# A change to a kernel

A Trainium2 kernel in raw Bass. Each change is traced through the code before it is run; then its result is given, and at the end why.

## The inputs

The reference program's inputs, by name, type and shape:

~~~text
x: float32 [625, 512]
src: int32 [20625]
dst: int32 [20625]
edge_type_4: int32 [20625]
edge_weight: float32 [20625]
L0_gnn_W_self: float32 [512, 512]
L0_gnn_b_self: float32 [512]
L0_gnn_W_rel: float32 [4, 512, 512]
L0_gnn_b_rel: float32 [4, 512]
L0_gnn_ln1_g: float32 [512]
L0_gnn_ln1_b: float32 [512]
L0_gnn_ln2_g: float32 [512]
L0_gnn_ln2_b: float32 [512]
L0_gnn_W_ffn1: float32 [512, 1024]
L0_gnn_b_ffn1: float32 [1024]
L0_gnn_W_ffn2: float32 [1024, 512]
L0_gnn_b_ffn2: float32 [512]
~~~

## The kernel

This version passes the check below. Parts that the changes do not touch are left out, as marked.

~~~python
from contextlib import ExitStack
import concourse.bass as bass
from concourse import mybir
F32 = mybir.dt.float32
F32R = mybir.dt.float32r
F16 = mybir.dt.float16
I32 = mybir.dt.int32
ALU = mybir.AluOpType
ACT = mybir.ActivationFunctionType
AX = mybir.AxisListType
P = 128
LO_SCALE = 4096.0
EPS = 1e-5
def gnn_layer(nc, x, src, dst, etype, ew, W_self, b_self, W_rel, b_rel, ln1_g, ln1_b, ln2_g, ln2_b,
              W1, b1, W2, b2, out):
    N, D = x.shape
    E = src.shape[0]
    R = W_rel.shape[0]
    F = W1.shape[1]
    KD = D // P
    KF = F // P
    NT = -(-N // P)
    NP = NT * P
    ROWS = [min(P, N - c * P) for c in range(NT)]
    EK = N // 5
    ET = E // EK
    EG = 3
    EP = ET // EG
    BW = 16
    BC = BW * R
    NB = NP // BW
    HB = 4
    HC = HB * BC
    HD = HB * BW
    NQ = NB // HB
    SL = 6
    RING = 2 * SL
    assert EK * ET == E and EG * EP == ET and R * EK <= 512
    UC = 1024
    FG = [(0, 3 * P), (3 * P, NP - 3 * P)]
    base = nc.sbuf_base + (-nc.sbuf_base) % 64
    def sb(name, shape, dt, kb):
        return nc.alloc_sbuf_tensor_at(name, shape, dt, offset=base + int(kb * 1024))
# ... lines 44 to 47 left out
    x1T_hi = sb("x1T_hi", [P, KD, NP], F32R, 64)
    x1T_lo = sb("x1T_lo", [P, KD, NP], F32R, 74)
# ... lines 50 to 52 left out
    AT_hi = sb("AT_hi", [P, 2, NT, HC], F32R, 102)
    AT_lo = sb("AT_lo", [P, 2, NT, HC], F32R, 112)
    A32 = sb("A32", [P, NT, HC], F32, 122)
    G_hi = sb("G_hi", [P, KD, R, P], F32R, 127)
    G_lo = sb("G_lo", [P, KD, R, P], F32R, 135)
    h32 = sb("h32", [P, NT, D], F32, 127)
    hT = [sb("hT0", [P, 2, KD, P], F32R, 122), sb("hT1", [P, 2, KD, P], F32R, 137)]
    h_hi = sb("h_hi", [P, NT, D], F32R, 143)
    h_lo = sb("h_lo", [P, NT, D], F32R, 153)
    x1 = sb("x1", [P, NT, D], F32, 163)
    bself_bc = sb("bself_bc", [P, D], F32, 173)
    g1_bc = sb("g1_bc", [P, D], F32, 175)
    b1_bc = sb("b1_bc", [P, D], F32, 177)
    stage = sb("stage", [P, 3, UC], F32, 179)
    fields = sb("fields", [P, 4, ET], F32, 191)
# ... lines 68 to 71 left out
    ones = sb("ones", [P, P], F32, 195.75)
# ... lines 73 to 80 left out
    f_i32 = sb("f_i32", [P, NB + 8], I32, 206.5)
# ... lines 82 to 84 left out
    TF = sb("TF", [EP, 4, EG * EK], F32, 108)
    w16 = sb("w16", [EP, EG * EK], F16, 114)
    iota_blk = sb("iota_blk", [P, NB], F32, 115)
    ind = sb("ind", [EP, EG, NB], F32, 115.25)
    ov = sb("ov", [EP, EG, NB], F32, 116)
    uu = sb("uu", [EP, EG, NB], F32, 116.5)
    u2 = sb("u2", [EP, EG, NB], F32, 117)
    vv = sb("vv", [EP, EG, NB], F32, 117.5)
    fcol = sb("fcol", [P, NB], F32, 118)
# ... lines 94 to 106 left out
    stats = small[:, 0:30].rearrange("p (c s) -> p c s", s=6)
    mv = small[:, 30:40].rearrange("p (c s) -> p c s", s=2)
    rstd = small[:, 40:45]
    nmr = small[:, 45:50]
# ... lines 111 to 113 left out
    dmin = small[0:EP, 65:65 + EG]
    dmax = small[0:EP, 68:68 + EG]
    dminm = small[0:EP, 71:71 + EG]
    negt = small[0:EP, 132:132 + EG]
    vsum = small[0:EP, 135:136]
# ... lines 119 to 130 left out
    psA = nc.alloc_psum_tensor("psA", [P, NT, 512], F32)
    psG = nc.alloc_psum_tensor("psG", [P, 2, 512], F32)
    psX = nc.alloc_psum_tensor("psX", [P, 512], F32)
    psGk = psG[:, :, :].rearrange("p b (k n) -> p (b k) n", k=2)
    ctx = ExitStack()
    with ctx:
        def sem(name):
            return ctx.enter_context(nc.semaphore(name))
        dst_in = sem("dst_in")
        edges_in = sem("edges_in")
        x_in = [sem(f"x_in{c}") for c in range(NT)]
        consts_in = sem("consts_in")
        stage_in = [sem(f"stage_in{i}") for i in range(3)]
# ... lines 144 to 151 left out
        first_in = sem("first_in")
        eT = sem("eT")
        find = sem("find")
        fcnt = sem("fcnt")
        viol = sem("viol")
        vcnt = sem("vcnt")
        regs_in = sem("regs_in")
        xstat = sem("xstat")
        xrstd = sem("xrstd")
        xnmr = sem("xnmr")
        h_act = sem("h_act")
        h_los = sem("h_los")
        h_bs = sem("h_bs")
        w_hi = sem("w_hi")
        w_lo = sem("w_lo")
        w1_lo = sem("w1_lo")
        hT_ps = sem("hT_ps")
        hT_a = sem("hT_a")
        hT_b = sem("hT_b")
        self_ps = sem("self_ps")
        turned = sem("turned")
        xpad = sem("xpad")
# ... lines 174 to 221 left out
        units = []
# ... lines 223 to 229 left out
        U_SELF, U_REL = 2, 2 + 2 * R
        for k in range(KD):
            units.append((W1[k * P:(k + 1) * P, :], W1_hi[:, k, :], W1_lo[:, k, :]))
        U_W1 = U_REL + KD
# ... lines 234 to 236 left out
        NU = len(units)
        def stage_view(u):
            v = stage[:, u % 3, :]
            return v if U_REL <= u < U_W1 else v.rearrange("p (k n) -> p k n", k=2)
        def split(u):
            if u < U_REL:
                return w_lo, u + 1
            return (w1_lo, u - U_REL + 1) if u < U_W1 else (w_lo, u + 1 - KD)
        def f32(ap):
            return ap.bitcast(F32)
        def self_bank(c):
            return [psX[:, :], psG[:, 1, :]][c % 2]
        def ybank(c):
            return [psG[:, 0, :], psG[:, 1, :], psX[:, :]][c % 3]
        def low_part(eng, u):
            eng.wait_ge(w_hi, u + 1)
            done = split(u)[0]
            eng.tensor_tensor(units[u][2], stage_view(u), f32(units[u][1]), ALU.subtract).then_inc(done, 1)
        def ln1_pool(c):
            g, pool, m = nc.gpsimd, nc.gpsimd, ROWS[c]
            pool.wait_ge(ln1_v, c + 1)
            g.tensor_scalar(ve1[0:m], mv1[0:m, 1:2], EPS, None, ALU.add).then_inc(ln1_s, 1)
            pool.wait_ge(ln1_s, 2 * c + 1)
            g.tensor_tensor(rs1[0:m], ve1[0:m], mhalf[0:m, 0:1], ALU.pow).then_inc(ln1_r, 1)
            pool.wait_ge(xhat_in, c + 1)
            g.tensor_tensor(tbuf[0:m, :], tbuf[0:m, :], g1_bc[0:m, :], ALU.mult).then_inc(ln1_s, 1)
            pool.wait_ge(ln1_s, 2 * c + 2)
            g.tensor_tensor(x1[0:m, c, :], tbuf[0:m, :], b1_bc[0:m, :], ALU.add).then_inc(x1_in, 1)
        def ln1_act(c):
            a, m = nc.scalar, ROWS[c]
            a.wait_ge(ln1_n, c + 1)
            a.activation(tbuf[0:m, :], tbuf[0:m, :], ACT.Identity, scale=rs1[0:m], bias=nm1[0:m]).then_inc(xhat_in, 1)
        def turn_act(c):
            a, m = nc.scalar, ROWS[c]
            a.wait_ge(xT_ps, c + 1)
            a.copy(x1T_hi[:, :, c * P:c * P + m],
                   psX[:, :].rearrange("p (k m) -> p k m", k=KD)[:, :, 0:m]).then_inc(xT_a, 1)
        @block.sync
        def _(sp):
            sp.dma_start(raw[:, 1, :], dst.rearrange("(p e) -> p e", p=EP)).then_inc(dst_in, 16)
            sp.dma_start(raw[:, 2, :], etype.rearrange("(p e) -> p e", p=EP)).then_inc(edges_in, 16)
            for c in range(NT):
                sp.dma_start(h32[0:ROWS[c], c, :], x[c * P:c * P + ROWS[c], :]).then_inc(x_in[c], 16)
                if c == 0:
                    for u in range(3):
                        sp.dma_start(stage_view(u), units[u][0]).then_inc(stage_in[u % 3], 16)
            for u in range(3, NU):
                sp.wait_ge(*split(u - 3))
                sp.dma_start(stage_view(u), units[u][0]).then_inc(stage_in[u % 3], 16)
            sp.wait_ge(W_ps, NT)
            for c in range(NT):
                sp.dma_start(x_again[0:ROWS[c], c, :], x[c * P:c * P + ROWS[c], :]).then_inc(late_in, 16)
            for buf, v in ((g2_bc, ln2_g), (b2_bc, ln2_b), (bf2_bc, b2)):
                sp.dma_start(buf[:, :], v.rearrange("(a d) -> a d", a=1).broadcast_to([P, D])).then_inc(late_in, 16)
            for c in range(NT):
                sp.wait_ge(y_out, c + 1)
                sp.dma_start(out[c * P:c * P + ROWS[c], :], ybuf[0:ROWS[c], c % 2, :]).then_inc(out_done[c % 2], 16)
            for i in range(2):
                sp.wait_ge(out_done[i], 16 * len(range(i, NT, 2)))
        @block.gpsimd
        def _(pool):
            chain = [0]
            def link(ins):
                chain[0] += 1
                ins.then_inc(pchain, 1)
                pool.wait_ge(pchain, chain[0])
            g = nc.gpsimd
            g.iota(iota_src[:, :], [[1, NP]], base=0, channel_multiplier=0, allow_small_or_imprecise_dtypes=True)
# ... lines 305 to 319 left out
            g.memset(zeros[:, :], 0.0).then_inc(iotas, 1)
            pool.wait_ge(xstat, NT)
            link(g.tensor_scalar(var_e, mv[:, :, 1], EPS, None, ALU.add))
            g.tensor_tensor(rstd, var_e, mhalf, ALU.pow).then_inc(xrstd, 1)
            for u in range(U_SELF):
                low_part(pool, u)
            pool.wait_ge(consts_in, 16 * 5)
            for c in range(NT):
                m = ROWS[c]
                pool.wait_ge(h_act, 2 * (c + 1))
                g.tensor_tensor(x1[0:m, c, :], h32[0:m, c, :], bself_bc[0:m, :], ALU.add).then_inc(h_bs, 1)
                g.tensor_tensor(h_lo[0:m, c, :], h32[0:m, c, :], f32(h_hi[0:m, c, :]), ALU.subtract).then_inc(h_los, 1)
            for u in range(U_SELF, U_REL):
                low_part(pool, u)
            for q in range(NQ):
                pool.wait_ge(A_ev, q + 1)
                if q >= 1:
                    pool.wait_ge(D_ps, q)
                link(g.tensor_tensor(A_sum[:, :], A32[:, 0, :], A32[:, 1, :], ALU.add))
                for s in range(2, NT):
                    i = g.tensor_tensor(A_sum[:, :], A_sum[:, :], A32[:, s, :], ALU.add)
# ... lines 341 to 345 left out
            ln1_pool(NT - 1)
            pool.wait_ge(W_ps, NT)
            for u in range(U_W1, NU):
                low_part(pool, u)
            pool.wait_ge(late_in, 16 * (NT + 3))
            for c in range(NT):
                m = ROWS[c]
                pool.wait_ge(xT_ps, c + 1)
                g.tensor_tensor(x_again[0:m, c, :], x_again[0:m, c, :], b2_bc[0:m, :], ALU.add)
                g.tensor_tensor(x1[0:m, c, :], x1[0:m, c, :], bf2_bc[0:m, :], ALU.add).then_inc(x1b, 1)
            for c in range(NT):
                m, b = ROWS[c], c % 2
                pool.wait_ge(ln2_v, c + 1)
                link(g.tensor_scalar(ve2[0:m, b:b + 1], mv2[0:m, b, 1:2], EPS, None, ALU.add))
                g.tensor_tensor(rs2[0:m, b:b + 1], ve2[0:m, b:b + 1], mhalf[0:m, 0:1], ALU.pow).then_inc(ln2_r, 1)
        @block.scalar
        def _(act):
            a = nc.scalar
            act.dma_start(raw[:, 3, :], ew.bitcast(I32).rearrange("(p e) -> p e", p=EP)).then_inc(edges_in, 16)
            act.dma_start(raw[:, 0, :], src.rearrange("(p e) -> p e", p=EP)).then_inc(edges_in, 16)
            for buf, v in ((bself_bc, b_self), (g1_bc, ln1_g), (b1_bc, ln1_b)):
                act.dma_start(buf[:, :], v.rearrange("(a d) -> a d", a=1).broadcast_to([P, D])).then_inc(consts_in, 16)
            act.dma_start(brel_sb[:, :], b_rel).then_inc(consts_in, 16)
            with nc.allow_non_contiguous_dma("bias by partition"):
                act.dma_start(bf1, b1.rearrange("(f p) -> p f", p=P)).then_inc(consts_in, 16)
            def high_part(u):
                act.wait_ge(stage_in[u % 3], 16 * (u // 3 + 1))
                if u == U_REL:
                    act.wait_ge(blk_used, NB)
                if u == U_W1:
                    act.wait_ge(G_ps, NQ)
                a.copy(units[u][1], stage_view(u)).then_inc(w_hi, 1)
            act.wait_ge(edges_in, 16 * 3)
            a.copy(w16[:, :], raw[:, 3, :].bitcast(F32)).then_inc(w_high_in, 1)
            act.wait_ge(w_high_in, 1)
            a.copy(TF[:, 2, :], w16[:, :]).then_inc(w_high_in, 1)
            a.copy(TF[:, 0, :], raw[:, 0, :]).then_inc(srcs, 1)
            high_part(0)
            high_part(1)
            act.wait_ge(xnmr, 1)
            for c in range(NT):
                m = ROWS[c]
                a.activation(h_hi[0:m, c, :], h32[0:m, c, :], ACT.Relu, scale=rstd[0:m, c:c + 1],
                             bias=nmr[0:m, c:c + 1]).then_inc(h_act, 1)
                act.wait_ge(h_act, 2 * c + 1)
                a.activation(h32[0:m, c, :], h32[0:m, c, :], ACT.Relu, scale=rstd[0:m, c:c + 1],
                             bias=nmr[0:m, c:c + 1]).then_inc(h_act, 1)
            for c in range(NT):
                m = ROWS[c]
                if c >= 1:
                    high_part(2 * c)
                    high_part(2 * c + 1)
                act.wait_ge(hT_ps, c + 1)
                if c >= 2:
                    act.wait_ge(self_ps, c - 1)
                a.copy(hT[c % 2][:, 0, :, 0:m],
                       psG[:, 0, :].rearrange("p (k m) -> p k m", k=KD)[:, :, 0:m]).then_inc(hT_a, 1)
            def A_low_weights(q):
                act.wait_ge(A_ps, q + 1)
                if q == 0:
                    act.wait_ge(self_ps, NT)
                if q >= 1:
                    act.wait_ge(A_s, q)
                    act.wait_ge(AT_b, q)
                a.mul(A32[:, :, :], psA[:, :, HC:2 * HC], 1.0 / LO_SCALE).then_inc(A_lo_ev, 1)
            def A_high(q):
                act.wait_ge(A_ev, q + 1)
                if q >= 2:
                    act.wait_ge(G_ps, q - 1)
                a.copy(AT_hi[:, q % 2, :, :], A32[:, :, :]).then_inc(AT_a, 1)
            def G_high(q):
                act.wait_ge(G_ps, q + 1)
                if q == 0:
                    act.wait_ge(h_bs, NT)
                    act.wait_ge(h_los, NT)
                    act.wait_ge(hT_ps, NT)
                if q % 2 == 0 and q >= 2:
                    act.wait_ge(W_ps, q // 2)
                h = q % 2
                a.copy(G_hi[:, :, :, h * HD:(h + 1) * HD],
                       psGk.rearrange("p k (d r) -> p k r d", r=R)).then_inc(G_a, 1)
            A_low_weights(0)
            A_high(0)
            for q in range(NQ):
# ... lines 430 to 436 left out
                else:
                    G_high(q)
                    if q + 1 < NQ:
                        A_low_weights(q + 1)
                        A_high(q + 1)
            for u in range(U_REL, U_W1):
                high_part(u)
            ln1_act(NT - 1)
            turn_act(NT - 1)
            for u in range(U_W1, NU):
                high_part(u)
            i = 0
            for g0, n in FG:
                for f in range(KF):
                    act.wait_ge(U_ps, i + 1)
                    if i >= 2:
                        act.wait_ge(U_b, i - 1)
                    a.activation(u32[:, i % 2, 0:n], psA[:, i % NT, 0:n], ACT.Gelu,
                                 bias=bf1[:, f:f + 1]).then_inc(U_g, 1)
                    i += 1
            for c in range(NT):
                m, b = ROWS[c], c % 2
                act.wait_ge(ln2_n, c + 1)
                a.activation(t2buf[0:m, b, :], t2buf[0:m, b, :], ACT.Identity, scale=rs2[0:m, b:b + 1],
                             bias=nm2[0:m, b:b + 1]).then_inc(y_hat, 1)
        @block.vector
        def _(dve):
            v = nc.vector
            chain = [0]
            def link(ins):
                chain[0] += 1
                ins.then_inc(dchain, 1)
                dve.wait_ge(dchain, chain[0])
            v.memset(small[:, 0:45], 0.0)
            dve.wait_ge(dst_in, 16)
            dst_t = raw[:, 1, :].rearrange("p (g e) -> p g e", g=EG)
            link(v.tensor_reduce(dmax, dst_t, AX.X, ALU.max))
            dve.wait_ge(iotas, 1)
            blk3 = iota_blk[0:EP, :].unsqueeze(1).broadcast_to([EP, EG, NB])
            v.tensor_tensor(ind[:, :, :], blk3, dmax.unsqueeze(2).broadcast_to([EP, EG, NB]), ALU.is_gt).then_inc(find, 1)
            v.tensor_reduce(dmin, dst_t, AX.X, ALU.min)
            dve.wait_ge(fcnt, 1)
            link(v.tensor_scalar(fcol[:, :], psX[:, 0:NB], float(ET - SL), None, ALU.min))
            v.tensor_copy(f_i32[:, 0:NB], fcol[:, :]).then_inc(first_in, 1)
            for c in range(NT):
                m = ROWS[c]
                dve.wait_ge(x_in[c], 16)
                link(v.bn_stats(stats[0:m, c, :], h32[0:m, c, :]))
                v.bn_aggr(mv[0:m, c, :], stats[0:m, c, :]).then_inc(xstat, 1)
            dve.wait_ge(edges_in, 16 * 3)
            v.scalar_tensor_tensor(out=TF[:, 1, :], in0=raw[:, 1, :], scalar=float(R), in1=raw[:, 2, :],
                                   op0=ALU.mult, op1=ALU.add)
            dve.wait_ge(w_high_in, 2)
            link(v.tensor_tensor(TF[:, 3, :], raw[:, 3, :].bitcast(F32), TF[:, 2, :], ALU.subtract))
            v.tensor_scalar(TF[:, 3, :], TF[:, 3, :], LO_SCALE, None, ALU.mult).then_inc(efields, 1)
            dve.wait_ge(xrstd, 1)
            v.scalar_tensor_tensor(out=nmr, in0=mv[:, :, 0], scalar=-1.0, in1=rstd, op0=ALU.mult,
                                   op1=ALU.mult).then_inc(xnmr, 1)
            dve.wait_ge(eT, 1)
            for b in range(2):
                i = v.tensor_copy(
                    fields[0:EK, 2 * b:2 * b + 2, :].rearrange("e f (p g) -> e f g p", g=EG),
                    psG[0:EK, b, 0:2 * ET].rearrange("e (f g p) -> e f g p", f=2, g=EG))
                i.then_inc(turned, 1)
            def count_misses():
                link(v.tensor_scalar(dminm, dmin, float(-BW), None, ALU.add))
                link(v.tensor_tensor(ov[:, :, :], blk3, dminm.unsqueeze(2).broadcast_to([EP, EG, NB]), ALU.is_gt))
                v.tensor_tensor(ov[:, :, :], ov[:, :, :], ind[:, :, :], ALU.is_gt)
                link(v.tensor_tensor(uu[:, :, :], fcol[0:EP, :].unsqueeze(1).broadcast_to([EP, EG, NB]),
                                     negt.unsqueeze(2).broadcast_to([EP, EG, NB]), ALU.add))
                link(v.scalar_tensor_tensor(out=u2[:, :, :], in0=uu[:, :, :], scalar=float(SL - 1), in1=uu[:, :, :],
                                            op0=ALU.add, op1=ALU.mult))
                link(v.scalar_tensor_tensor(out=vv[:, :, :], in0=u2[:, :, :], scalar=1.0, in1=ov[:, :, :],
                                            op0=ALU.is_gt, op1=ALU.mult))
                v.tensor_reduce(vsum, vv[:, :, :], AX.XY, ALU.add).then_inc(viol, 1)
            def pick(b, first):
                v.tensor_tensor(slot[0:EK, b % 2, :, :], fields[0:EK, :, bass.ds(first, SL)],
                                key_off[0:EK, b, :].unsqueeze(2).broadcast_to([EK, 4, SL]), ALU.subtract).then_inc(gath, 1)
            def build(b):
                dve.wait_ge(gath, b + 1)
                f = slot[0:EK, b % 2, :, :]
                v.tensor_tensor(keq[0:EK, :, :], iota_key[0:EK, :].unsqueeze(1).broadcast_to([EK, SL, BC]),
                                f[:, 1, :].unsqueeze(2).broadcast_to([EK, SL, BC]), ALU.is_equal).then_inc(keq_in, 1)
                if b >= 2:
                    dve.wait_ge(blk_used, b - 1)
                s0 = (b % 2) * SL
                for j in range(SL):
                    v.tensor_scalar(onehot[0:EK, s0 + j, :], iota_src[0:EK, :], f[:, 0, j:j + 1], None, ALU.is_equal)
                dve.wait_ge(keq_in, b + 1)
                v.tensor_tensor(wkey[0:EK, s0:s0 + SL, :].rearrange("e s (h n) -> e s h n", h=2),
                                keq[0:EK, :, :].unsqueeze(2).broadcast_to([EK, SL, 2, BC]),
                                f[:, 2:4, :].rearrange("e h s -> e s h").unsqueeze(3).broadcast_to([EK, SL, 2, BC]),
                                ALU.mult).then_inc(blk_in, 1)
            def low_A(q):
                dve.wait_ge(AT_a, q + 1)
                if q >= 2:
                    dve.wait_ge(G_ps, q - 1)
                v.tensor_tensor(AT_lo[:, q % 2, :, :], A32[:, :, :], f32(AT_hi[:, q % 2, :, :]),
                                ALU.subtract).then_inc(AT_b, 1)
            def firsts(q):
                return [dve.value_load(f_i32[0:1, HB * q + i:HB * q + i + 1], min_val=0, max_val=ET - SL)
                        for i in range(HB)]
            def evac_A(q):
                dve.wait_ge(A_lo_ev, q + 1)
                v.tensor_tensor(A32[:, :, :], psA[:, :, 0:HC], A32[:, :, :], ALU.add).then_inc(A_ev, 1)
            def evac_G(q):
                h = q % 2
                dve.wait_ge(G_a, q + 1)
                v.tensor_tensor(G_lo[:, :, :, h * HD:(h + 1) * HD], psGk.rearrange("p k (d r) -> p k r d", r=R),
                                f32(G_hi[:, :, :, h * HD:(h + 1) * HD]), ALU.subtract).then_inc(G_b, 1)
            def evac_D(q):
                h = q % 2
                dve.wait_ge(D_ps, q + 1)
                if q % 2 == 0 and q >= 2:
                    dve.wait_ge(W_ps, q // 2)
                v.tensor_tensor(dm[:, :], psX[0:R, 0:HC], mask_r[:, :], ALU.mult).then_inc(D_m, 1)
                dve.wait_ge(D_m, q + 1)
                v.tensor_reduce(D4[:, h * HD:(h + 1) * HD], dm[:, :].rearrange("k (d r) -> k d r", r=R),
                                AX.X, ALU.add).then_inc(D_ev, 1)
            def inv_deg(c):
                m = ROWS[c]
                dve.wait_ge(deg_ps, c + 1)
                v.tensor_scalar(rdeg[0:m, c:c + 1], psG[0:m, 0, 0:1], 1.0, None, ALU.max).then_inc(deg_m, 1)
                dve.wait_ge(deg_m, c + 1)
                v.reciprocal(rdeg[0:m, c:c + 1], rdeg[0:m, c:c + 1]).then_inc(deg_ev, 1)
            def ln1_a(c):
                m = ROWS[c]
                dve.wait_ge(W_ps, c + 1)
                dve.wait_ge(deg_ev, c + 1)
                if c >= 1:
                    dve.wait_ge(x1_in, c)
                v.scalar_tensor_tensor(out=tbuf[0:m, :], in0=psX[0:m, :], scalar=rdeg[0:m, c:c + 1],
                                       in1=x1[0:m, c, :], op0=ALU.mult, op1=ALU.add).then_inc(t_out, 1)
                dve.wait_ge(t_out, 2 * c + 1)
                v.bn_stats(st1[0:m], tbuf[0:m, :]).then_inc(t_out, 1)
                dve.wait_ge(t_out, 2 * c + 2)
                v.bn_aggr(mv1[0:m], st1[0:m]).then_inc(ln1_v, 1)
            def ln1_b_(c):
                m = ROWS[c]
                dve.wait_ge(ln1_r, c + 1)
                v.scalar_tensor_tensor(out=nm1[0:m], in0=mv1[0:m, 0:1], scalar=-1.0, in1=rs1[0:m],
                                       op0=ALU.mult, op1=ALU.mult).then_inc(ln1_n, 1)
            def turn_low(c):
                m = ROWS[c]
                dve.wait_ge(xT_a, c + 1)
                v.tensor_tensor(x1T_lo[:, :, c * P:c * P + m],
                                psX[:, :].rearrange("p (k m) -> p k m", k=KD)[:, :, 0:m],
                                f32(x1T_hi[:, :, c * P:c * P + m]), ALU.subtract).then_inc(xT_b, 1)
            def general(q):
                with dve.If(flag > 0):
                    dve.wait_ge(blk_used, HB * (q + 1))
                    with dve.Fori(0, ET) as t:
                        v.tensor_copy(gslot[0:EK, :], fields[0:EK, :, bass.ds(t, 1)].squeeze(2)).then_inc(gen_m, 1)
                        dve.wait_ge(gen_m, t * 2 + (q * ET * 2 + 1))
                        v.tensor_scalar(gslot[0:EK, 1:2], gslot[0:EK, 1:2], float(q * HC), None,
                                        ALU.subtract).then_inc(gen_m, 1)
                        dve.wait_ge(gen_m, t * 2 + (q * ET * 2 + 2))
                        v.tensor_scalar(onehot[0:EK, 0, :], iota_src[0:EK, :], gslot[0:EK, 0:1], None, ALU.is_equal)
                        for part in range(2):
                            i = v.tensor_scalar(gkey[0:EK, part * HC:(part + 1) * HC], iota_src[0:EK, 0:HC],
                                                gslot[0:EK, 1:2], gslot[0:EK, 2 + part:3 + part],
                                                ALU.is_equal, ALU.mult)
                        i.then_inc(gen_in, 1)
                        dve.wait_ge(gen_used, t + (q * ET + 1))
            dve.wait_ge(first_in, 1)
            r = firsts(0)
            def self_low(c):
                m = ROWS[c]
                dve.wait_ge(hT_a, c + 1)
                v.tensor_tensor(hT[c % 2][:, 1, :, 0:m], psG[:, 0, :].rearrange("p (k m) -> p k m", k=KD)[:, :, 0:m],
                                f32(hT[c % 2][:, 0, :, 0:m]), ALU.subtract).then_inc(hT_b, 1)
            def self_add(c):
                m = ROWS[c]
                dve.wait_ge(self_ps, c + 1)
                dve.wait_ge(h_bs, c + 1)
                v.tensor_tensor(x1[0:m, c, :], self_bank(c)[0:m], x1[0:m, c, :], ALU.add).then_inc(self_ev, 1)
            def next_block(b):
                pick(b, r[b % HB])
                build(b)
            dve.wait_ge(turned, 2)
            next_block(0)
            next_block(1)
            count_misses()
            dve.wait_ge(vcnt, 1)
            v.tensor_copy(f_i32[:, NB:NB + 1], psX[:, 64:65]).then_inc(regs_in, 1)
            self_low(0)
            self_low(1)
            next_block(2)
            self_add(0)
            self_low(2)
            self_add(1)
            self_low(3)
            next_block(3)
            dve.wait_ge(regs_in, 1)
            flag = dve.value_load(f_i32[0:1, NB:NB + 1], min_val=0, max_val=1 << 20)
            self_add(2)
            self_low(4)
            self_add(3)
            self_add(4)
            v.memset(f32(x1T_hi[:, :, N:NP]), 0.0)
            v.memset(f32(x1T_lo[:, :, N:NP]), 0.0).then_inc(xpad, 1)
            general(0)
            r = firsts(1)
            next_block(HB)
            evac_A(0)
            next_block(HB + 1)
            low_A(0)
            next_block(HB + 2)
            next_block(HB + 3)
            general(1)
            for q in range(NQ):
                c, b = q // 2, HB * (q + 2)
                after, more = q + 1 < NQ, q + 2 < NQ
                if more:
# ... lines 651 to 692 left out
            for c in range(NT):
# ... lines 694 to 697 left out
                link(v.bn_stats(st2[0:m, b, :], t2buf[0:m, b, :]))
                v.bn_aggr(mv2[0:m, b, :], st2[0:m, b, :]).then_inc(ln2_v, 1)
                dve.wait_ge(ln2_r, c + 1)
                v.scalar_tensor_tensor(out=nm2[0:m, b:b + 1], in0=mv2[0:m, b, 0:1], scalar=-1.0, in1=rs2[0:m, b:b + 1],
                                       op0=ALU.mult, op1=ALU.mult).then_inc(ln2_n, 1)
                dve.wait_ge(y_hat, c + 1)
                v.tensor_tensor(t2buf[0:m, b, :], t2buf[0:m, b, :], g2_bc[0:m, :], ALU.mult).then_inc(y_g, 1)
                dve.wait_ge(y_g, c + 1)
                if c >= 2:
                    dve.wait_ge(out_done[b], 16 * (c // 2))
                v.tensor_tensor(ybuf[0:m, b, :], t2buf[0:m, b, :], x_again[0:m, c, :], ALU.add).then_inc(y_out, 1)
        @block.tensor
        def _(pe):
            def mm(o, l, r, start, stop=False):
                return nc.tensor.matmul(o, l, r, start=start, stop=stop, skip_group_check=True)
            pe.wait_ge(iotas, 1)
            pe.wait_ge(find, 1)
            for g in range(EG):
                i = mm(psX[:, 0:NB], ones[0:EP, :], ind[:, g, :], g == 0, g == EG - 1)
            i.then_inc(fcnt, 1)
            pe.wait_ge(efields, 1)
            pe.wait_ge(srcs, 1)
            for f in range(4):
                for g in range(EG):
                    c0 = (f % 2) * ET + g * EP
                    i = nc.tensor.transpose(psG[0:EK, f // 2, c0:c0 + EP], TF[:, f, g * EK:(g + 1) * EK],
                                            ident[0:EP, 0:EP])
            i.then_inc(eT, 1)
            def turn_h(c):
                m = ROWS[c]
                pe.wait_ge(h_act, 2 * (c + 1))
                if c >= 1:
                    pe.wait_ge(hT_b, c)
                for k in range(KD):
                    i = nc.tensor.transpose(psG[:, 0, k * P:k * P + m], h32[0:m, c, k * P:(k + 1) * P],
                                            ident[0:m, 0:m])
                i.then_inc(hT_ps, 1)
            def self_product(c):
                m = ROWS[c]
                pe.wait_ge(hT_b, c + 1)
                pe.wait_ge(w_lo, U_SELF)
                if c >= 2:
                    pe.wait_ge(self_ev, c - 1)
                t, o = hT[c % 2], self_bank(c)[0:m]
                for k in range(KD):
                    mm(o, t[:, 0, k, 0:m], wself_hi[:, k, :], k == 0)
                    mm(o, t[:, 1, k, 0:m], wself_hi[:, k, :], False)
                    i = mm(o, t[:, 0, k, 0:m], wself_lo[:, k, :], False, k == KD - 1)
                i.then_inc(self_ps, 1)
            def build(q, blocks):
                for i in blocks:
                    b = HB * q + i
                    pe.wait_ge(blk_in, b + 1)
                    for j in range(SL):
                        s = (b % 2) * SL + j
                        for t in range(NT):
                            o = psA[:, t, :].rearrange("p (h n) -> p h n", h=2)[:, :, i * BC:(i + 1) * BC]
                            last = mm(o, onehot[0:EK, s, t * P:(t + 1) * P], wkey[0:EK, s, :],
                                      i == 0 and j == 0, i == HB - 1 and j == SL - 1)
                    last.then_inc(blk_used, 1)
            def finish_A(q):
                with pe.If(flag > 0):
                    pe.wait_ge(gen_in, q * ET + 1)
                    general_tile(True).then_inc(gen_used, 1)
                    with pe.Fori(1, ET) as t:
                        pe.wait_ge(gen_in, t + (q * ET + 1))
                        general_tile(False).then_inc(gen_used, 1)
                mm(psA[0:64, NT - 1, 0:2], zeros[:, :], zeros[:, 0:2], False, True).then_inc(A_ps, 1)
            def general_tile(start):
                for t in range(NT):
                    i = mm(psA[:, t, :], onehot[0:EK, 0, t * P:(t + 1) * P], gkey[0:EK], start)
                return i
            def G_hi_A(q):
                pe.wait_ge(AT_a, q + 1)
                for k in range(KD):
                    for s in range(NT):
                        m = ROWS[s]
                        mm(psGk[:, k, :], h_hi[0:m, s, k * P:(k + 1) * P], AT_hi[0:m, q % 2, s, :], k % 2 == 0 and s == 0)
                        mm(psGk[:, k, :], h_lo[0:m, s, k * P:(k + 1) * P], AT_hi[0:m, q % 2, s, :], False)
            def G_lo_A(q):
                pe.wait_ge(AT_b, q + 1)
                for k in range(KD):
                    for s in range(NT):
                        m = ROWS[s]
                        last = mm(psGk[:, k, :], h_hi[0:m, s, k * P:(k + 1) * P], AT_lo[0:m, q % 2, s, :], False,
                                  s == NT - 1)
                last.then_inc(G_ps, 1)
            def degrees(q):
                pe.wait_ge(A_s, q + 1)
                if q >= 1:
                    pe.wait_ge(D_ev, q)
                mm(psX[:, 0:HC], ones[:, :], A_sum[:, :], True, True).then_inc(D_ps, 1)
            def turn_x1(c):
                m = ROWS[c]
                pe.wait_ge(x1_in, c + 1)
                for k in range(KD):
                    i = nc.tensor.transpose(psX[:, k * P:k * P + m], x1[0:m, c, k * P:(k + 1) * P], ident[0:m, 0:m])
                i.then_inc(xT_ps, 1)
            def rel_product(c):
                m = ROWS[c]
                pe.wait_ge(D_ev, 2 * c + 2)
                pe.wait_ge(G_b, 2 * c + 2)
                mm(psG[0:m, 0, 0:1], D4[:, 0:m], ones[0:R, 0:1], True, True).then_inc(deg_ps, 1)
                mm(psX[0:m, :], D4[:, 0:m], brel_sb[:, :], True)
                for r in range(R):
                    if c == 0:
                        pe.wait_ge(w_lo, U_SELF + 2 * (r + 1))
                    for k in range(KD):
                        mm(psX[0:m, :], G_hi[:, k, r, 0:m], wrel_hi[:, r, k, :], False)
                        mm(psX[0:m, :], G_lo[:, k, r, 0:m], wrel_hi[:, r, k, :], False)
                        i = mm(psX[0:m, :], G_hi[:, k, r, 0:m], wrel_lo[:, r, k, :], False,
                               r == R - 1 and k == KD - 1)
                i.then_inc(W_ps, 1)
            build(0, range(2))
            pe.wait_ge(viol, 1)
            mm(psX[:, 64:65], ones[0:EP, :], vsum, True, True).then_inc(vcnt, 1)
            pe.wait_ge(turned, 2)
            pe.wait_ge(regs_in, 1)
            flag = pe.value_load(f_i32[0:1, NB:NB + 1], min_val=0, max_val=1 << 20)
            for c in range(NT):
                turn_h(c)
                if c >= 1:
                    self_product(c - 1)
            self_product(NT - 1)
            build(0, range(2, 4))
            finish_A(0)
            pe.wait_ge(self_ev, NT)
            pe.wait_ge(h_los, NT)
            for q in range(NQ):
                if q + 1 < NQ:
                    pe.wait_ge(A_ev, q + 1)
                    build(q + 1, range(0, 2))
                if q >= 1:
                    pe.wait_ge(G_b, q)
                if q >= 2 and q % 2 == 0:
                    pe.wait_ge(deg_ev, q // 2)
                G_hi_A(q)
                if q % 2 == 0:
                    if q >= 2:
# ... lines 837 to 851 left out
            for g, (g0, n) in enumerate(FG):
                if g == 1:
                    pe.wait_ge(xT_b, NT)
                    pe.wait_ge(xpad, 1)
                for f in range(KF):
                    if i == 0:
# ... lines 858 to 869 left out
                    i += 1
            pe.wait_ge(*split(NU - 1))
            for c in range(NT):
                m = ROWS[c]
# ... lines 874 to 883 left out
_INS = ["x", "src", "dst", "edge_type_4", "edge_weight", "L0_gnn_W_self", "L0_gnn_b_self", "L0_gnn_W_rel",
        "L0_gnn_b_rel", "L0_gnn_ln1_g", "L0_gnn_ln1_b", "L0_gnn_ln2_g", "L0_gnn_ln2_b", "L0_gnn_W_ffn1",
        "L0_gnn_b_ffn1", "L0_gnn_W_ffn2", "L0_gnn_b_ffn2"]
def kernel(**inputs):
# ... lines 888 to 892 left out
    for name in _INS:
        a = np.ascontiguousarray(inputs[name])
        arrays[f"in_{name}"] = a
        args.append(nc.dram_tensor(f"in_{name}", a.shape, mybir.dt.from_np(a.dtype), kind="ExternalInput").ap())
    shape = inputs["x"].shape
    args.append(nc.dram_tensor("out_0", shape, F32, kind="ExternalOutput").ap())
# ... lines 899 to 902 left out
~~~

## The check

Each version is built for the chip and then run in the instruction-level simulator with its race detector on. The run must end, and the outputs must be finite and agree with the reference within bounds. A version can fail by a data race, a semaphore race, a deadlock, NaN or inf, wrong values, a read of memory that it has not written, or a refusal by the build. The simulator fills memory that was never written with NaN and refuses most reads of bytes that still belong to an earlier tile. The race detector takes semaphore waits and drains, with what follows from them, as order. Queue order serves between TensorE's matmuls and transposes, except in the row-tile case below; on another engine it does not order a compute instruction's write after an earlier compute instruction's read, whatever the distance. It also counts as data races, when nothing orders them, two engines on one PSUM bank and 32-partition quadrant, reads included; two matmuls from different row tiles of one tiling mode into one bank and quadrant; and two Pool instructions in which different Q7 cores both read or both write the same 16 partitions, the cores being counted from each operand's start partition. A wait on an engine's compute instruction covers its earlier compute instructions. Most reads of SBUF or PSUM bytes last written under another tensor's name are refused, padding included.

## Change 1, to the kernel above

~~~diff
--- before.py
+++ after.py
@@ -56,7 +56,7 @@
     G_hi = sb("G_hi", [P, KD, R, P], F32R, 127)
     G_lo = sb("G_lo", [P, KD, R, P], F32R, 135)
     h32 = sb("h32", [P, NT, D], F32, 127)
-    hT = [sb("hT0", [P, 2, KD, P], F32R, 122), sb("hT1", [P, 2, KD, P], F32R, 137)]
+    hT = [sb("hT0", [P, 2, KD, P], F32R, 56), sb("hT1", [P, 2, KD, P], F32R, 137)]
     h_hi = sb("h_hi", [P, NT, D], F32R, 143)
     h_lo = sb("h_lo", [P, NT, D], F32R, 153)
     x1 = sb("x1", [P, NT, D], F32, 163)
@@ -160,6 +160,7 @@
         xrstd = sem("xrstd")
         xnmr = sem("xnmr")
         h_act = sem("h_act")
+        h_his = sem("h_his")
         h_los = sem("h_los")
         h_bs = sem("h_bs")
         w_hi = sem("w_hi")
@@ -277,11 +278,9 @@
             sp.dma_start(raw[:, 2, :], etype.rearrange("(p e) -> p e", p=EP)).then_inc(edges_in, 16)
             for c in range(NT):
                 sp.dma_start(h32[0:ROWS[c], c, :], x[c * P:c * P + ROWS[c], :]).then_inc(x_in[c], 16)
-                if c == 0:
-                    for u in range(3):
-                        sp.dma_start(stage_view(u), units[u][0]).then_inc(stage_in[u % 3], 16)
-            for u in range(3, NU):
-                sp.wait_ge(*split(u - 3))
+            for u in range(NU):
+                if u >= 3:
+                    sp.wait_ge(*split(u - 3))
                 sp.dma_start(stage_view(u), units[u][0]).then_inc(stage_in[u % 3], 16)
             sp.wait_ge(W_ps, NT)
             for c in range(NT):
@@ -326,10 +325,15 @@
             pool.wait_ge(consts_in, 16 * 5)
             for c in range(NT):
                 m = ROWS[c]
-                pool.wait_ge(h_act, 2 * (c + 1))
+                pool.wait_ge(h_act, c + 1)
                 g.tensor_tensor(x1[0:m, c, :], h32[0:m, c, :], bself_bc[0:m, :], ALU.add).then_inc(h_bs, 1)
+            for c in range(NT):
+                m = ROWS[c]
+                pool.wait_ge(h_his, c + 1)
                 g.tensor_tensor(h_lo[0:m, c, :], h32[0:m, c, :], f32(h_hi[0:m, c, :]), ALU.subtract).then_inc(h_los, 1)
             for u in range(U_SELF, U_REL):
+                if u == U_REL - 2:
+                    pool.wait_ge(self_ps, NT)
                 low_part(pool, u)
             for q in range(NQ):
                 pool.wait_ge(A_ev, q + 1)
@@ -383,27 +387,35 @@
             high_part(0)
             high_part(1)
             act.wait_ge(xnmr, 1)
-            for c in range(NT):
-                m = ROWS[c]
-                a.activation(h_hi[0:m, c, :], h32[0:m, c, :], ACT.Relu, scale=rstd[0:m, c:c + 1],
-                             bias=nmr[0:m, c:c + 1]).then_inc(h_act, 1)
-                act.wait_ge(h_act, 2 * c + 1)
+            def h_of(c):
+                m = ROWS[c]
                 a.activation(h32[0:m, c, :], h32[0:m, c, :], ACT.Relu, scale=rstd[0:m, c:c + 1],
                              bias=nmr[0:m, c:c + 1]).then_inc(h_act, 1)
-            for c in range(NT):
-                m = ROWS[c]
-                if c >= 1:
-                    high_part(2 * c)
-                    high_part(2 * c + 1)
+            def h_high(c):
+                a.copy(h_hi[0:ROWS[c], c, :], h32[0:ROWS[c], c, :]).then_inc(h_his, 1)
+            def hT_high(c):
+                m = ROWS[c]
                 act.wait_ge(hT_ps, c + 1)
                 if c >= 2:
                     act.wait_ge(self_ps, c - 1)
                 a.copy(hT[c % 2][:, 0, :, 0:m],
                        psG[:, 0, :].rearrange("p (k m) -> p k m", k=KD)[:, :, 0:m]).then_inc(hT_a, 1)
+            h_of(0)
+            hT_high(0)
+            for c in range(1, NT):
+                h_of(c)
+            act.wait_ge(h_act, NT)
+            hT_high(1)
+            for c in range(NT):
+                h_high(c)
+            for c in range(2, NT):
+                high_part(2 * c - 2)
+                high_part(2 * c - 1)
+                hT_high(c)
+            high_part(2 * NT - 2)
+            high_part(2 * NT - 1)
             def A_low_weights(q):
                 act.wait_ge(A_ps, q + 1)
-                if q == 0:
-                    act.wait_ge(self_ps, NT)
                 if q >= 1:
                     act.wait_ge(A_s, q)
                     act.wait_ge(AT_b, q)
@@ -418,7 +430,7 @@
                 if q == 0:
                     act.wait_ge(h_bs, NT)
                     act.wait_ge(h_los, NT)
-                    act.wait_ge(hT_ps, NT)
+                    act.wait_ge(self_ps, NT)
                 if q % 2 == 0 and q >= 2:
                     act.wait_ge(W_ps, q // 2)
                 h = q % 2
@@ -443,8 +455,6 @@
                 high_part(u)
             ln1_act(NT - 1)
             turn_act(NT - 1)
-            for u in range(U_W1, NU):
-                high_part(u)
             i = 0
             for g0, n in FG:
                 for f in range(KF):
@@ -453,6 +463,8 @@
                         act.wait_ge(U_b, i - 1)
                     a.activation(u32[:, i % 2, 0:n], psA[:, i % NT, 0:n], ACT.Gelu,
                                  bias=bf1[:, f:f + 1]).then_inc(U_g, 1)
+                    if i % 2 == 1 and U_W1 + i // 2 < NU:
+                        high_part(U_W1 + i // 2)
                     i += 1
             for c in range(NT):
                 m, b = ROWS[c], c % 2
@@ -467,6 +479,17 @@
                 chain[0] += 1
                 ins.then_inc(dchain, 1)
                 dve.wait_ge(dchain, chain[0])
+            def count_misses():
+                link(v.tensor_scalar(dminm, dmin, float(-BW), None, ALU.add))
+                link(v.tensor_tensor(ov[:, :, :], blk3, dminm.unsqueeze(2).broadcast_to([EP, EG, NB]), ALU.is_gt))
+                v.tensor_tensor(ov[:, :, :], ov[:, :, :], ind[:, :, :], ALU.is_gt)
+                link(v.tensor_tensor(uu[:, :, :], fcol[0:EP, :].unsqueeze(1).broadcast_to([EP, EG, NB]),
+                                     negt.unsqueeze(2).broadcast_to([EP, EG, NB]), ALU.add))
+                link(v.scalar_tensor_tensor(out=u2[:, :, :], in0=uu[:, :, :], scalar=float(SL - 1), in1=uu[:, :, :],
+                                            op0=ALU.add, op1=ALU.mult))
+                link(v.scalar_tensor_tensor(out=vv[:, :, :], in0=u2[:, :, :], scalar=1.0, in1=ov[:, :, :],
+                                            op0=ALU.is_gt, op1=ALU.mult))
+                v.tensor_reduce(vsum, vv[:, :, :], AX.XY, ALU.add).then_inc(viol, 1)
             v.memset(small[:, 0:45], 0.0)
             dve.wait_ge(dst_in, 16)
             dst_t = raw[:, 1, :].rearrange("p (g e) -> p g e", g=EG)
@@ -478,37 +501,23 @@
             dve.wait_ge(fcnt, 1)
             link(v.tensor_scalar(fcol[:, :], psX[:, 0:NB], float(ET - SL), None, ALU.min))
             v.tensor_copy(f_i32[:, 0:NB], fcol[:, :]).then_inc(first_in, 1)
-            for c in range(NT):
-                m = ROWS[c]
-                dve.wait_ge(x_in[c], 16)
-                link(v.bn_stats(stats[0:m, c, :], h32[0:m, c, :]))
-                v.bn_aggr(mv[0:m, c, :], stats[0:m, c, :]).then_inc(xstat, 1)
+            count_misses()
             dve.wait_ge(edges_in, 16 * 3)
             v.scalar_tensor_tensor(out=TF[:, 1, :], in0=raw[:, 1, :], scalar=float(R), in1=raw[:, 2, :],
                                    op0=ALU.mult, op1=ALU.add)
             dve.wait_ge(w_high_in, 2)
             link(v.tensor_tensor(TF[:, 3, :], raw[:, 3, :].bitcast(F32), TF[:, 2, :], ALU.subtract))
             v.tensor_scalar(TF[:, 3, :], TF[:, 3, :], LO_SCALE, None, ALU.mult).then_inc(efields, 1)
+            for c in range(NT):
+                m = ROWS[c]
+                dve.wait_ge(x_in[c], 16)
+                link(v.bn_stats(stats[0:m, c, :], h32[0:m, c, :]))
+                v.bn_aggr(mv[0:m, c, :], stats[0:m, c, :]).then_inc(xstat, 1)
+            dve.wait_ge(vcnt, 1)
+            v.tensor_copy(f_i32[:, NB:NB + 1], psX[:, 64:65]).then_inc(regs_in, 1)
             dve.wait_ge(xrstd, 1)
             v.scalar_tensor_tensor(out=nmr, in0=mv[:, :, 0], scalar=-1.0, in1=rstd, op0=ALU.mult,
                                    op1=ALU.mult).then_inc(xnmr, 1)
-            dve.wait_ge(eT, 1)
-            for b in range(2):
-                i = v.tensor_copy(
-                    fields[0:EK, 2 * b:2 * b + 2, :].rearrange("e f (p g) -> e f g p", g=EG),
-                    psG[0:EK, b, 0:2 * ET].rearrange("e (f g p) -> e f g p", f=2, g=EG))
-                i.then_inc(turned, 1)
-            def count_misses():
-                link(v.tensor_scalar(dminm, dmin, float(-BW), None, ALU.add))
-                link(v.tensor_tensor(ov[:, :, :], blk3, dminm.unsqueeze(2).broadcast_to([EP, EG, NB]), ALU.is_gt))
-                v.tensor_tensor(ov[:, :, :], ov[:, :, :], ind[:, :, :], ALU.is_gt)
-                link(v.tensor_tensor(uu[:, :, :], fcol[0:EP, :].unsqueeze(1).broadcast_to([EP, EG, NB]),
-                                     negt.unsqueeze(2).broadcast_to([EP, EG, NB]), ALU.add))
-                link(v.scalar_tensor_tensor(out=u2[:, :, :], in0=uu[:, :, :], scalar=float(SL - 1), in1=uu[:, :, :],
-                                            op0=ALU.add, op1=ALU.mult))
-                link(v.scalar_tensor_tensor(out=vv[:, :, :], in0=u2[:, :, :], scalar=1.0, in1=ov[:, :, :],
-                                            op0=ALU.is_gt, op1=ALU.mult))
-                v.tensor_reduce(vsum, vv[:, :, :], AX.XY, ALU.add).then_inc(viol, 1)
             def pick(b, first):
                 v.tensor_tensor(slot[0:EK, b % 2, :, :], fields[0:EK, :, bass.ds(first, SL)],
                                 key_off[0:EK, b, :].unsqueeze(2).broadcast_to([EK, 4, SL]), ALU.subtract).then_inc(gath, 1)
@@ -598,8 +607,6 @@
                                                 ALU.is_equal, ALU.mult)
                         i.then_inc(gen_in, 1)
                         dve.wait_ge(gen_used, t + (q * ET + 1))
-            dve.wait_ge(first_in, 1)
-            r = firsts(0)
             def self_low(c):
                 m = ROWS[c]
                 dve.wait_ge(hT_a, c + 1)
@@ -613,34 +620,34 @@
             def next_block(b):
                 pick(b, r[b % HB])
                 build(b)
+            dve.wait_ge(first_in, 1)
+            dve.wait_ge(regs_in, 1)
+            r = firsts(0)
+            flag = dve.value_load(f_i32[0:1, NB:NB + 1], min_val=0, max_val=1 << 20)
+            dve.wait_ge(eT, 1)
+            for b in range(2):
+                i = v.tensor_copy(
+                    fields[0:EK, 2 * b:2 * b + 2, :].rearrange("e f (p g) -> e f g p", g=EG),
+                    psA[0:EK, b, 0:2 * ET].rearrange("e (f g p) -> e f g p", f=2, g=EG))
+                i.then_inc(turned, 1)
+            self_low(0)
             dve.wait_ge(turned, 2)
             next_block(0)
-            next_block(1)
-            count_misses()
-            dve.wait_ge(vcnt, 1)
-            v.tensor_copy(f_i32[:, NB:NB + 1], psX[:, 64:65]).then_inc(regs_in, 1)
-            self_low(0)
-            self_low(1)
-            next_block(2)
-            self_add(0)
-            self_low(2)
-            self_add(1)
-            self_low(3)
-            next_block(3)
-            dve.wait_ge(regs_in, 1)
-            flag = dve.value_load(f_i32[0:1, NB:NB + 1], min_val=0, max_val=1 << 20)
-            self_add(2)
-            self_low(4)
-            self_add(3)
-            self_add(4)
-            v.memset(f32(x1T_hi[:, :, N:NP]), 0.0)
-            v.memset(f32(x1T_lo[:, :, N:NP]), 0.0).then_inc(xpad, 1)
+            for i in range(1, HB):
+                self_low(i)
+                self_add(i - 1)
+                next_block(i)
+            self_low(NT - 1)
+            self_add(NT - 2)
             general(0)
             r = firsts(1)
             next_block(HB)
             evac_A(0)
             next_block(HB + 1)
             low_A(0)
+            self_add(NT - 1)
+            v.memset(f32(x1T_hi[:, :, N:NP]), 0.0)
+            v.memset(f32(x1T_lo[:, :, N:NP]), 0.0).then_inc(xpad, 1)
             next_block(HB + 2)
             next_block(HB + 3)
             general(1)
@@ -715,17 +722,19 @@
             for g in range(EG):
                 i = mm(psX[:, 0:NB], ones[0:EP, :], ind[:, g, :], g == 0, g == EG - 1)
             i.then_inc(fcnt, 1)
+            pe.wait_ge(viol, 1)
+            mm(psX[:, 64:65], ones[0:EP, :], vsum, True, True).then_inc(vcnt, 1)
             pe.wait_ge(efields, 1)
             pe.wait_ge(srcs, 1)
             for f in range(4):
                 for g in range(EG):
                     c0 = (f % 2) * ET + g * EP
-                    i = nc.tensor.transpose(psG[0:EK, f // 2, c0:c0 + EP], TF[:, f, g * EK:(g + 1) * EK],
+                    i = nc.tensor.transpose(psA[0:EK, f // 2, c0:c0 + EP], TF[:, f, g * EK:(g + 1) * EK],
                                             ident[0:EP, 0:EP])
             i.then_inc(eT, 1)
             def turn_h(c):
                 m = ROWS[c]
-                pe.wait_ge(h_act, 2 * (c + 1))
+                pe.wait_ge(h_act, c + 1)
                 if c >= 1:
                     pe.wait_ge(hT_b, c)
                 for k in range(KD):
@@ -808,25 +817,27 @@
                         i = mm(psX[0:m, :], G_hi[:, k, r, 0:m], wrel_lo[:, r, k, :], False,
                                r == R - 1 and k == KD - 1)
                 i.then_inc(W_ps, 1)
-            build(0, range(2))
-            pe.wait_ge(viol, 1)
-            mm(psX[:, 64:65], ones[0:EP, :], vsum, True, True).then_inc(vcnt, 1)
-            pe.wait_ge(turned, 2)
             pe.wait_ge(regs_in, 1)
             flag = pe.value_load(f_i32[0:1, NB:NB + 1], min_val=0, max_val=1 << 20)
-            for c in range(NT):
-                turn_h(c)
-                if c >= 1:
-                    self_product(c - 1)
+            turn_h(0)
+            turn_h(1)
+            self_product(0)
+            pe.wait_ge(turned, 2)
+            for i in range(HB):
+                build(0, range(i, i + 1))
+                if i + 2 < NT:
+                    turn_h(i + 2)
+                if i + 1 < NT - 1:
+                    self_product(i + 1)
+            finish_A(0)
             self_product(NT - 1)
-            build(0, range(2, 4))
-            finish_A(0)
-            pe.wait_ge(self_ev, NT)
-            pe.wait_ge(h_los, NT)
             for q in range(NQ):
                 if q + 1 < NQ:
                     pe.wait_ge(A_ev, q + 1)
                     build(q + 1, range(0, 2))
+                if q == 0:
+                    pe.wait_ge(self_ev, NT)
+                    pe.wait_ge(h_los, NT)
                 if q >= 1:
                     pe.wait_ge(G_b, q)
                 if q >= 2 and q % 2 == 0:
~~~

### Trace

1. Hunks in order.
 - hT0 moves from 122 to 56 KiB. The semaphore `h_his` is new.
 - SP sends all x loads before the stage loads.
 - Pool splits its bias/h_lo loop and waits `self_ps` before unit U_REL-2.
 - ACT is split into h_of, h_high and hT_high. `self_ps` leaves A_low_weights(0), and G_high(0) waits it in place of `hT_ps`.
 - The W2 high parts move into the Gelu loop.
 - DVE runs count_misses and the flag copy early, reads the fields from psA, and reorders its first quarter.
 - PE forms vcnt early, transposes the edges into psA, interleaves the builds with the self products, and moves `self_ev`/`h_los`.

2. Shapes. psA with NT banks beside psG (2) and psX (1) gives NT=5, NP=640. The 10 KiB spacing of h32 fits D=512, KD=4. `R * EK <= 512` and 2·HC=512 fit R=4, HC=256, NB=40, NQ=10, U_SELF=2, U_REL=10, U_W1=14. EK is at most 128.

3. hT0 is 2·4·128·4 = 4096 bytes, so 56 to 60 KiB. What lies there is in lines left out. Pool's new wait at u=8 suggests the low relation weights of unit 8. Under that reading, `pool.wait_ge(self_ps, NT)` stands before that write. self_ps 5 follows every PE read of hT0; the ACT and DVE accesses precede it through hT_a and hT_b. Unit 9's 4 KiB would be 60 to 64. The printed lines show no conflict; the placement itself cannot be confirmed.

4. A32, 5·256·4 = 5 KiB at 122 to 127, no longer overlaps hT0. Dropping `act.wait_ge(self_ps, NT)` in A_low_weights(0) is therefore free as far as the printed tensors go: h32 begins at 127.

5. h32 (127 to 137) and hT1 (137 to 141) lie under G_hi and G_lo. Can G_high(0) overwrite bytes still being read? Pool's reads are covered by h_bs and h_los 5. PE's reads of h32 and hT1 are covered by self_ps 5. ACT's own h_high reads: Pool waited h_his before h_los, so `act.wait_ge(h_los, NT)` orders them too. evac_G(0) follows through G_a. Closed.

6. h_of to h_high: does the copy read an unfinished h32? `act.wait_ge(h_act, NT)` stands before the first h_high. Pool waits h_act c+1 for x1 and h_his c+1 for h_lo; h_his also implies the earlier h_of. PE's turn_h waits h_act c+1, which now counts one per chunk. G_hi_A(0) comes after PE's h_los 5, which implies all of h_hi.

7. count_misses early: who has written its inputs? dmin is unlinked, but the linked fcol operation follows it and its wait covers dmin and ind. blk3 was awaited by iotas. negt's writer is left out; if it is among Pool's set-up ahead of the zeros memset, `iotas` covers it. Overlap with the still-live TF: 4·3·EK·4 is at most 6144 bytes, 108 to 114; w16 ends at 114.75, and ov, uu, u2, vv, fcol begin at 116 or later. Closed apart from the unseen negt line.

8. psX: PE's ind product, then DVE's fcol read, then viol, then `psX[:, 64:65]`, then vcnt and DVE's copy, then regs_in. self_product(0) writes psX after PE's `wait_ge(regs_in, 1)`. No two engines meet in this bank.

9. psA banks 0 and 1: transposes, eT, DVE's two copies, turned 2. PE waits turned 2 before build(0) first writes psA. Width 2·ET is what fitted a psG bank. The first build matmul has start at i=0, j=0 and M=128, so, as the Trainium skill's PSUM page states, it clears the bits of the whole bank in the quadrants written; bits left by transposes do not matter.

10. psG bank 0: turn_h(c) waits hT_b c; ACT reads, hT_a, DVE reads, hT_b. Bank 1 and psX alternate as self_bank: product 2 waits self_ev 1, product 3 waits 2, product 4 waits 3. G_hi_A(0) and any later psX use on PE follow self_ev 5. build(1) now precedes that wait but touches only psA, guarded by A_ev 1.

11. Deadlock by hand, start. DVE reaches vcnt after xstat; PE needs only viol for it. Pool gets xstat 5 and gives xrstd; nmr gives xnmr. ACT: high_part(0), (1), h_of(0), hT_high(0). PE has eT, regs_in, turn_h(0). DVE copies the fields, self_low(0), next_block(0). PE turn_h(1) has hT_b 1, and product 0 has w_lo 2 from Pool.

12. Middle trip, DVE i=2: self_low(2) needs hT_a 3. ACT passes h_high, high_part(2), (3); load 3 needs w_lo 1. hT_ps 3 comes after PE build 0, with hT_b 2. self_add(1) needs product 1, issued next. next_block(2) needs blk_used 1. At i=3: hT_a 4 needs units 4 and 5, loads after w_lo 2 and 3; low_part(2) needs only h_his 5, already past. Product 2 has hT_b 3 and self_ev 1.

13. Last trip: hT_high(4) needs units 6, 7, with loads after w_lo 4, 5 and self_ps 3. PE's turn_h(4) has hT_b 4. finish_A(0) does not need product 4, and DVE's general(0) stands behind self_low(4) and self_add(3), both satisfiable. ACT's units 8, 9 load after w_lo 6, 7; Pool reaches 8 before blocking on self_ps. Then A_ps 1, A_lo_ev, A_ev 1, AT_a 1; DVE's self_add(4) needs product 4, which needs hT_b 5 and self_ev 3. PE's build(1) blocks 4 and 5 exist, because next_block(5) precedes low_A(0) and needs blk_used 4. DVE's next_block(6) needs blk_used 5, given by block 4. No cycle.

14. DVE slot and keq reuse: pick(2) overwrites the slot read by build(0); the gath 2 wait inside build(1) came between. One-hots wait blk_used b-1. x1T padding remains after self_add(4), hence after all self products.

15. W2 high parts: i=1, 3, 5, 7 copy units 14 to 17 if NU=18 (F=1024). Unit 17's load needs low_part(14), whose w_hi 15 comes at i=1; Pool's other wait is W_ps 5. PE needs `split(NU - 1)` only after its loop as printed. DVE's U loop is partly left out; an x1b wait inside it would be circular, but its natural place is the output loop. W2's bytes are only written later than before, so no earlier reader is newly endangered.

16. Weighing: no printed line yields a fault. The riskiest access is hT0 at 56 KiB, closed under the inferred layout by Pool's `self_ps` wait; next are G_high's overlap, closed by h_los and self_ps, and the unseen negt and x1b lines. The forecast is a pass.

Verdict before the run: it passes the check (chance of passing: 82 in 100).

### Result

The version passed the check.

## Why change 1 passed

A near version deadlocked:

~~~text
DeadlockException: Deadlock detected!
simulate(): machine quiescent with 23 timeline(s) still parked — deadlock:
  core 0 I-130: parked on SemWait { wait: SyncWait { sync_type: semaphore, id: 135, ant_name: Some("w_lo"), wait_mode: sem_ge_imm, wait_value: Some(3), wait_reg: None }, receive_overhead_ns: 0 }
  core 0 I-225: parked on SemWait { wait: SyncWait { sync_type: semaphore, id: 131, ant_name: Some("h_his"), wait_mode: sem_ge_imm, wait_value: Some(4), wait_reg: None }, receive_overhead_ns: 35 }
[cut]
~~~

From that version to this one:

~~~diff
--- before.py
+++ after.py
@@ -406,11 +406,11 @@
                 h_of(c)
             act.wait_ge(h_act, NT)
-            for c in range(1, NT):
-                h_high(c - 1)
-                if c >= 2:
-                    high_part(2 * c - 2)
-                    high_part(2 * c - 1)
+            hT_high(1)
+            for c in range(NT):
+                h_high(c)
+            for c in range(2, NT):
+                high_part(2 * c - 2)
+                high_part(2 * c - 1)
                 hT_high(c)
-            h_high(NT - 1)
             high_part(2 * NT - 2)
             high_part(2 * NT - 1)
~~~

The easiest place to break was the ring of stage loads, ACT copies and Pool differences. Pool now takes the whole loop with `pool.wait_ge(h_his, c + 1)` before `low_part(pool, u)` for u = 2, while SP issues load u only after `sp.wait_ge(*split(u - 3))`.

In the near version ACT ran `h_high(c - 1)` and then, from c = 2, two high parts per trip. At c = 3 it had issued h_high(0), (1) and (2), so h_his could reach only 3, and then came high_part(5). Load 5 needs split(2), which is w_lo 3, the increment of low_part(2). Pool stood at h_his 4. The message shows both waits, `w_lo` at 3 and `h_his` at 4; I-130 is likely SP's and I-225 likely Pool's. ACT's own wait on `stage_in` falls in the cut part, so it is likely.

The passing version issues `for c in range(NT): h_high(c)` before high_part(2). These copies wait on nothing beyond the earlier `act.wait_ge(h_act, NT)` and hT_high(1), so h_his reaches 5. Pool then needs w_hi 3, which high_part(2) gives, and w_lo 3 follows. The rule comes from the code: ACT's queue must not put a copy that needs low_part(2) ahead of an h_high that Pool awaits first.

On a chip. No chip run of this version is shown, and a pass in the simulator leaves that open.

The trace in hindsight. The forecast was right. Step 12 decided it, by placing the h_high copies ahead of high_part(2) and following w_lo 3 to low_part(2).

One statement there is false: "low_part(2) needs only h_his 5". It also waits `w_hi, u + 1`, which is 3; high_part(2) gives it, so the conclusion stands. The other printed counts recomputed agree.

Steps 3, 7 and 15 rested partly on left-out lines: the tensors at 56 to 64 KiB, the writer of negt, and the DVE loop that may wait on x1b. The pass settles these for the checked run only: no race, unwritten read or hang was met there. The unit layout guessed in step 3 remains unprinted.

To carry over. When work on an engine is regrouped so that it finishes one whole loop before serving a three-slot staging ring, check that the engine feeding that loop issues all of it before any copy whose load waits on a slot freed after the loop.
